# A change to a kernel

A Trainium2 kernel in Tile for eight cores. Each change is traced through the code before it is run; then its result is given, and at the end why.

## The inputs

From the reference program:

~~~python
kernel_name = 'mk_rec_standalone_d1_rec_9885f0'
~~~

The reference program's inputs, by name, type and shape, before any split over the cores:

~~~text
r_inputs: bfloat16 [4096, 201, 64]
L0_rec_att_bn_gamma: bfloat16 [192]
L0_rec_att_bn_beta: bfloat16 [192]
L0_rec_att_bn_mean: bfloat16 [192]
L0_rec_att_bn_var: bfloat16 [192]
L0_rec_att_W1: bfloat16 [192, 128]
L0_rec_att_b1: bfloat16 [128]
L0_rec_att_W2: bfloat16 [128, 64]
L0_rec_att_b2: bfloat16 [64]
L0_rec_att_W3: bfloat16 [64, 1]
L0_rec_att_b3: bfloat16 [1]
L0_rec_din_bn_gamma: bfloat16 [128]
L0_rec_din_bn_beta: bfloat16 [128]
L0_rec_din_bn_mean: bfloat16 [128]
L0_rec_din_bn_var: bfloat16 [128]
L0_rec_din_W1: bfloat16 [128, 200]
L0_rec_din_b1: bfloat16 [200]
L0_rec_din_W2: bfloat16 [200, 80]
L0_rec_din_b2: bfloat16 [80]
L0_rec_f_W: bfloat16 [80, 1]
L0_rec_f_b: bfloat16 [1]
~~~

## The kernel

This version passes the check below.

~~~python
import concourse.tile as tile
from concourse import bass, mybir
from concourse import dve_ops
BF = mybir.dt.bfloat16
F32 = mybir.dt.float32
ALU = mybir.AluOpType
ACTF = mybir.ActivationFunctionType
NB = 512
BLK = 32
NBLK = NB // BLK
SL = 50
IB = 25
NI = NBLK * IB
CH = 4
NCH = NI // CH
EPS = 0.001
SLOPE = 0.0003
def input_shard_spec():
    return {"r_inputs": (("core_a", "core_b", "hbm"), None, None)}
def kernel(tc, ins, outs):
    nc = tc.nc
    x = ins["r_inputs"]
    P = {k[len("L0_rec_"):]: v for k, v in ins.items() if k != "r_inputs"}
    out = outs[0]
    PE = mybir.EngineType.PE
    from contextlib import ExitStack
    with ExitStack() as es:
        es.enter_context(nc.allow_non_contiguous_dma(reason="small parameter vectors"))
        es.enter_context(nc.allow_low_precision(reason="bf16 activations"))
        cst = es.enter_context(tc.sbuf_pool(name="cst", bufs=1))
        xnp = es.enter_context(tc.sbuf_pool(name="xn", bufs=NBLK))
        xtp = es.enter_context(tc.sbuf_pool(name="xt", bufs=6))
        h1p = es.enter_context(tc.sbuf_pool(name="h1", bufs=4))
        h2p = es.enter_context(tc.sbuf_pool(name="h2", bufs=6))
        aip = es.enter_context(tc.sbuf_pool(name="ai", bufs=2))
        map_ = es.enter_context(tc.sbuf_pool(name="ma", bufs=2))
        pl1 = es.enter_context(tc.psum_pool(name="pl1", bufs=2))
        pl2 = es.enter_context(tc.psum_pool(name="pl2", bufs=2))
        pz = es.enter_context(tc.psum_pool(name="pz", bufs=1))
        pw = es.enter_context(tc.psum_pool(name="pw", bufs=1))
        news = cst.tile([128, 4, 64], BF, name="news")
        nc.scalar.dma_start(out=news[:], in_=x[:, 200, :].rearrange("(n p) d -> p n d", p=128))
        w1 = cst.tile([64, 3, 128], BF, name="w1")
        nc.scalar.dma_start(out=w1[:], in_=P["att_W1"].rearrange("(c p) h -> p c h", p=64))
        av = cst.tile([64, 4, 3], BF, name="av")
        for q, n in enumerate(("gamma", "beta", "mean", "var")):
            eng = nc.scalar if q % 2 else nc.gpsimd
            eng.dma_start(out=av[:, q, :], in_=P["att_bn_" + n].rearrange("(c p) -> p c", p=64))
        b1 = cst.tile([128, 1], BF, name="b1")
        nc.gpsimd.dma_start(out=b1[:], in_=P["att_b1"].rearrange("(p o) -> p o", o=1))
        w2 = cst.tile([128, 64], BF, name="w2")
        nc.scalar.dma_start(out=w2[:], in_=P["att_W2"][:, :])
        b2 = cst.tile([128, 1], BF, name="b2")
        w3 = cst.tile([128, 2], BF, name="w3")
        nc.vector.memset(w3[:], 0.0)
        for r in range(2):
            nc.gpsimd.dma_start(out=b2[r * 64:(r + 1) * 64, :], in_=P["att_b2"].rearrange("(p o) -> p o", o=1))
            nc.gpsimd.dma_start(out=w3[r * 64:(r + 1) * 64, r:r + 1], in_=P["att_W3"][:, :])
        b3 = cst.tile([128, 1], BF, name="b3")
        nc.gpsimd.dma_start(out=b3[:], in_=P["att_b3"].rearrange("(o q) -> o q", o=1).to_broadcast([128, 1]))
        xn, xt = [None] * NBLK, [None] * NBLK
        def load(k):
            t = xnp.tile([128, SL * 64], BF, name="xn")
            nc.sync.dma_start(
                out=t[:], in_=x[k * BLK:(k + 1) * BLK, 0:200, :].rearrange("b (j s) d -> b j (s d)", j=4))
            xn[k] = t
        def flip(k):
            t = xtp.tile([128, IB, 128], BF, name="xt")
            nc.sync.dma_start_transpose(out=t[:], in_=xn[k][:])
            xt[k] = t
        load(0)
        load(1)
        ident = cst.tile([128, 128], BF, name="ident")
        nc.gpsimd.memset(ident[:], 1.0)
        nc.gpsimd.affine_select(out=ident[:], in_=ident[:], compare_op=ALU.is_equal, fill=0.0, base=0,
                                pattern=[[-1, 128]], channel_multiplier=1)
        mask = cst.tile([128, BLK], BF, name="mask")
        nc.gpsimd.memset(mask[:], 1.0)
        nc.gpsimd.affine_select(out=mask[:], in_=mask[:], compare_op=ALU.is_ge, fill=0.0, base=0,
                                pattern=[[-4, BLK]], channel_multiplier=1)
        nc.gpsimd.affine_select(out=mask[:], in_=mask[:], compare_op=ALU.is_ge, fill=0.0, base=3,
                                pattern=[[4, BLK]], channel_multiplier=-1)
        i32 = cst.tile([128, 32], F32, name="i32")
        nc.vector.tensor_reduce(out=i32[:], in_=ident[:].rearrange("p (q b) -> p b q", q=4), op=ALU.add,
                                axis=mybir.AxisListType.X)
        ind = cst.tile([128, CH, 32, 4], BF, name="ind")
        for i in range(CH):
            nc.vector.tensor_copy(out=ind[:, i, :, :], in_=i32[:].unsqueeze(2).to_broadcast([128, 32, 4]))
        half = cst.tile([128, 3], F32, name="half")
        nc.gpsimd.memset(half[:], -0.5)
        ve = cst.tile([64, 3], F32, name="ve")
        nc.gpsimd.tensor_scalar(out=ve[:], in0=av[:, 3, :], scalar1=EPS, scalar2=1.0, op0=ALU.add, op1=ALU.mult)
        sc = cst.tile([64, 3], F32, name="sc")
        nc.gpsimd.tensor_tensor(out=sc[:], in0=ve[:], in1=half[0:64, :], op=ALU.pow)
        nc.vector.tensor_mul(out=sc[:], in0=sc[:], in1=av[:, 0, :])
        sh = cst.tile([64, 3], F32, name="sh")
        nc.vector.tensor_mul(out=sh[:], in0=sc[:], in1=av[:, 2, :])
        nc.vector.tensor_sub(out=sh[:], in0=av[:, 1, :], in1=sh[:])
        w1f = cst.tile([64, 3, 128], F32, name="w1f")
        nc.vector.tensor_copy(out=w1f[:], in_=w1[:])
        ws_ = cst.tile([64, 3, 128], F32, name="ws_")
        for c in range(3):
            nc.vector.tensor_scalar(out=ws_[:, c, :], in0=w1f[:, c, :], scalar1=sc[:, c:c + 1], scalar2=None, op0=ALU.mult)
        aw = cst.tile([128, 128], BF, name="aw")
        bw = cst.tile([64, 128], BF, name="bw")
        nc.vector.tensor_sub(out=aw[0:64, :], in0=ws_[:, 0, :], in1=ws_[:, 1, :])
        nc.vector.tensor_add(out=bw[:], in0=ws_[:, 1, :], in1=ws_[:, 2, :])
        nc.gpsimd.dma_start(out=aw[64:128, :], in_=aw[0:64, :])
        b2f = cst.tile([128, 1], F32, name="b2f")
        nc.vector.tensor_copy(out=b2f[:], in_=b2[:])
        b3f = cst.tile([128, 1], F32, name="b3f")
        nc.vector.tensor_copy(out=b3f[:], in_=b3[:])
        newst = cst.tile([64, NB], BF, name="newst")
        pn = pl2.tile([64, NB], BF, name="p2")
        for n in range(4):
            nc.tensor.transpose(pn[:, n * 128:(n + 1) * 128], news[:, n, :], ident[:])
        nc.vector.tensor_copy(out=newst[:], in_=pn[:])
        pc0 = pz.tile([128, 1], F32, name="z")
        for c in range(3):
            nc.tensor.matmul(pc0[:], w1f[:, c, :], sh[:, c:c + 1], start=c == 0, stop=c == 2)
        const = cst.tile([128, 1], F32, name="const")
        nc.vector.tensor_add(out=const[:], in0=pc0[:], in1=b1[:])
        pc = pl2.tile([128, NB], F32, name="p2")
        nc.tensor.matmul(pc[:], bw[:], newst[:], start=True, stop=True)
        cc = cst.tile([128, NB], F32, name="cc")
        nc.vector.tensor_scalar(out=cc[:], in0=pc[:], scalar1=const[:, 0:1], scalar2=None, op0=ALU.add)
        ccx = cst.tile([128, NBLK, BLK, 4], F32, name="ccx")
        for k in range(NBLK):
            (nc.vector if k < 2 else nc.gpsimd).tensor_copy(
                out=ccx[:, k, :, :], in_=cc[:, k * BLK:(k + 1) * BLK].unsqueeze(2).to_broadcast([128, BLK, 4]))
        chl = cst.tile([128, NBLK, 4, BLK], BF, name="chl")
        ccv = cc[:].rearrange("h (k b) -> h k b", b=BLK)
        for r in range(2):
            nc.vector.tensor_copy(out=chl[:, :, 2 * r, :], in_=ccv)
            nc.vector.tensor_sub(out=chl[:, :, 2 * r + 1, :], in0=ccv, in1=chl[:, :, 2 * r, :])
        ce = cst.tile([128, NBLK, 128], BF, name="ce")
        for g in range(2):
            pe_ = pl1.tile([128, 8, 128], BF, name="p1")
            for k in range(8):
                nc.tensor.transpose(pe_[:, k, :], chl[:, g * 8 + k, :, :].rearrange("h a b -> h (a b)"), ident[:])
            nc.vector.tensor_copy(out=ce[:, g * 8:(g + 1) * 8, :], in_=pe_[:])
        flip(0)
        for k in range(2, NBLK):
            load(k)
            flip(k - 1)
        flip(NBLK - 1)
        dv = cst.tile([64, 4, 2], BF, name="dv")
        for q, n in enumerate(("gamma", "beta", "mean", "var")):
            nc.gpsimd.dma_start(out=dv[:, q, :], in_=P["din_bn_" + n].rearrange("(c p) -> p c", p=64))
        d1 = cst.tile([64, 2, 200], BF, name="d1")
        nc.gpsimd.dma_start(out=d1[:], in_=P["din_W1"].rearrange("(c p) h -> p c h", p=64))
        db1 = cst.tile([100, 2], BF, name="db1")
        nc.gpsimd.dma_start(out=db1[:], in_=P["din_b1"].rearrange("(c p) -> p c", p=100))
        d2 = cst.tile([100, 2, 80], BF, name="d2")
        nc.gpsimd.dma_start(out=d2[:], in_=P["din_W2"].rearrange("(c p) h -> p c h", p=100))
        db2 = cst.tile([80, 1], BF, name="db2")
        nc.gpsimd.dma_start(out=db2[:], in_=P["din_b2"].rearrange("(p o) -> p o", o=1))
        fw = cst.tile([80, 1], BF, name="fw")
        nc.gpsimd.dma_start(out=fw[:], in_=P["f_W"][:, :])
        fb = cst.tile([1, 1], BF, name="fb")
        nc.gpsimd.dma_start(out=fb[:], in_=P["f_b"].rearrange("(p o) -> p o", o=1))
        dve_ = cst.tile([64, 2], F32, name="dve_")
        nc.gpsimd.tensor_scalar(out=dve_[:], in0=dv[:, 3, :], scalar1=EPS, scalar2=1.0, op0=ALU.add, op1=ALU.mult)
        dsc = cst.tile([64, 2], F32, name="dsc")
        nc.gpsimd.tensor_tensor(out=dsc[:], in0=dve_[:], in1=half[0:64, 0:2], op=ALU.pow)
        nc.gpsimd.tensor_mul(out=dsc[:], in0=dsc[:], in1=dv[:, 0, :])
        dsh = cst.tile([64, 2], F32, name="dsh")
        nc.gpsimd.tensor_mul(out=dsh[:], in0=dsc[:], in1=dv[:, 2, :])
        nc.gpsimd.tensor_sub(out=dsh[:], in0=dv[:, 1, :], in1=dsh[:])
        d1f = cst.tile([64, 2, 200], F32, name="d1f")
        nc.gpsimd.tensor_copy(out=d1f[:], in_=d1[:])
        du = cst.tile([128, 200], BF, name="du")
        dn = cst.tile([64, 200], BF, name="dn")
        nc.gpsimd.tensor_scalar(out=du[0:64, :], in0=d1[:, 0, :], scalar1=dsc[:, 0:1], scalar2=1.0, op0=ALU.mult, op1=ALU.mult)
        nc.gpsimd.tensor_scalar(out=dn[:], in0=d1[:, 1, :], scalar1=dsc[:, 1:2], scalar2=1.0, op0=ALU.mult, op1=ALU.mult)
        nc.gpsimd.dma_start(out=du[64:128, :], in_=du[0:64, :])
        ust = cst.tile([128, NB], BF, name="ust")
        h1s, h2s = {}, {}
        zt, mas, wst = {}, {}, {}
        def segs(c):
            i = c * CH
            while i < (c + 1) * CH:
                k = i // IB
                e = min((c + 1) * CH, (k + 1) * IB)
                yield k, i - k * IB, e - i, i - c * CH
                i = e
        def l1(c):
            p = pl1.tile([128, 2, CH * 128], F32, name="p1")
            onact = c % 3 == 2
            for k, i0, n, o in segs(c):
                for r in range(2):
                    rs = slice(r * 64, (r + 1) * 64)
                    dst = p[:, r, o * 128:(o + n) * 128]
                    nc.tensor.matmul(dst, aw[rs, :], xt[k][rs, i0:i0 + n, :], start=True, stop=not onact)
                if onact:
                    for r in range(2):
                        rs = slice(r * 64, (r + 1) * 64)
                        dst = p[:, r, o * 128:(o + n) * 128]
                        nc.tensor.matmul(dst, ce[rs, k, :], ind[rs, 0:n, :, :], start=False, stop=True)
            h = h1p.tile([128, 2, CH * 128], BF, name="h1")
            if onact:
                nc.scalar.activation(out=h[:], in_=p[:], func=ACTF.Relu)
            else:
                for k, i0, n, o in segs(c):
                    sl = slice(o * 128, (o + n) * 128)
                    ss = list(segs(c))
                    rr = [slice(0, 2)] if len(ss) == 1 else [slice(0, 1), slice(1, 2)]
                    for r in rr:
                        m = (r.stop - r.start) * n
                        nc.vector.custom_op(
                            dve_ops.TENSOR_ADD_SAT,
                            out=h[:, r, sl].rearrange("p r (i q) -> p (r i) q", q=128),
                            in0=p[:, r, sl].rearrange("p r (i q) -> p (r i) q", q=128),
                            in1=ccx[:, k, :, :].rearrange("h b j -> h (b j)").unsqueeze(1).to_broadcast([128, m, 128]),
                            s0=3.4028234663852886e38, s1=0.0)
            h1s[c] = h
        def l2(c):
            p = pl2.tile([128, CH * 128], F32, name="p2")
            for r in range(2):
                nc.tensor.matmul(p[r * 64:(r + 1) * 64, :], w2[:], h1s[c][:, r, :], start=True, stop=True)
            h = h2p.tile([128, CH * 128], BF, name="h2")
            nc.scalar.activation(out=h[:], in_=p[:], func=ACTF.Relu, bias=b2f[:, 0:1])
            h2s[c] = h
        def l3(gi):
            k, i = divmod(gi, IB)
            c, o = divmod(gi, CH)
            if i == 0:
                zt[k] = pz.tile([128, SL], F32, name="z")
            nc.tensor.matmul(zt[k][:, 2 * i:2 * i + 2], h2s[c][:, o * 128:(o + 1) * 128], w3[:], start=True, stop=True)
            if i == IB - 1:
                a = aip.tile([128, SL], F32, name="ai")
                nc.scalar.activation(out=a[:], in_=zt[k][:], func=ACTF.Sigmoid, bias=b3f[:, 0:1])
                m = map_.tile([128, SL, BLK], BF, name="ma")
                nc.gpsimd.tensor_tensor(out=m[:], in0=mask[:].unsqueeze(1).to_broadcast([128, SL, BLK]),
                                        in1=a[:].unsqueeze(2).to_broadcast([128, SL, BLK]), op=ALU.mult)
                mas[k] = m
        def wsum(k, i):
            if i == 0:
                wst[k] = pw.tile([128, 2, BLK], F32, name="w")
            w = wst[k]
            nc.tensor.matmul(w[:], xn[k][:, i * 128:(i + 1) * 128], mas[k][:, 2 * i:2 * i + 2, :],
                             start=i == 0, stop=i == IB - 1)
            if i == IB - 1:
                for r in range(2):
                    rs = slice(r * 64, (r + 1) * 64)
                    nc.vector.tensor_copy(out=ust[rs, k * BLK:(k + 1) * BLK], in_=w[rs, r, :])
        G = 2
        zp = wp = 0
        ready = {}
        rnd = 0
        with tc.manual_schedule(engines={PE, mybir.EngineType.Activation, mybir.EngineType.DVE}):
            while wp < NI:
                g = rnd * G
                for c in range(g, g + G):
                    if c < NCH:
                        l1(c)
                for c in range(g - G, g):
                    if 0 <= c < NCH:
                        l2(c)
                n = 0
                while zp < NI and zp // CH < g - G and n < 12:
                    l3(zp)
                    zp += 1
                    n += 1
                    if zp % IB == 0:
                        ready[zp // IB - 1] = rnd
                        break
                n = 0
                while wp < NI and ready.get(wp // IB, rnd) + 2 < rnd and n < 12:
                    wsum(*divmod(wp, IB))
                    wp += 1
                    n += 1
                    if wp % IB == 0:
                        break
                rnd += 1
        pb = pz.tile([100, 2], F32, name="z")
        for m in range(2):
            for c in range(2):
                nc.tensor.matmul(pb[:, m:m + 1], d1f[:, c, m * 100:(m + 1) * 100], dsh[:, c:c + 1], start=c == 0, stop=c == 1)
        bd1 = cst.tile([100, 2], F32, name="bd1")
        nc.vector.tensor_add(out=bd1[:], in0=pb[:], in1=db1[:])
        bd2 = cst.tile([80, 1], F32, name="bd2")
        nc.vector.tensor_copy(out=bd2[:], in_=db2[:])
        fbf = cst.tile([1, 1], F32, name="fbf")
        nc.vector.tensor_copy(out=fbf[:], in_=fb[:])
        a1 = cst.tile([100, 2, NB], BF, name="a1")
        t1 = cst.tile([100, 2, NB], F32, name="t1")
        for m in range(2):
            pd = pl2.tile([100, NB], F32, name="p2")
            ms = slice(m * 100, (m + 1) * 100)
            nc.tensor.matmul(pd[:], du[:, ms], ust[:], start=True, stop=False)
            nc.tensor.matmul(pd[:], dn[:, ms], newst[:], start=False, stop=True)
            nc.scalar.activation(out=t1[:, m, :], in_=pd[:], func=ACTF.Identity, bias=bd1[:, m:m + 1])
            nc.vector.scalar_tensor_tensor(out=a1[:, m, :], in0=t1[:, m, :], scalar=SLOPE, in1=t1[:, m, :],
                                           op0=ALU.mult, op1=ALU.max)
        pd2 = pw.tile([80, NB], F32, name="w")
        for m in range(2):
            nc.tensor.matmul(pd2[:], d2[:, m, :], a1[:, m, :], start=m == 0, stop=m == 1)
        t2 = cst.tile([80, NB], F32, name="t2")
        nc.scalar.activation(out=t2[:], in_=pd2[:], func=ACTF.Identity, bias=bd2[:, 0:1])
        a2 = cst.tile([80, NB], BF, name="a2")
        nc.vector.scalar_tensor_tensor(out=a2[:], in0=t2[:], scalar=SLOPE, in1=t2[:], op0=ALU.mult, op1=ALU.max)
        pd3 = pz.tile([1, NB], F32, name="z")
        nc.tensor.matmul(pd3[:], fw[:], a2[:], start=True, stop=True)
        y = cst.tile([1, NB], BF, name="y")
        nc.scalar.activation(out=y[:], in_=pd3[:], func=ACTF.Sigmoid, bias=fbf[:, 0:1])
        every = cst.tile([1, 8, NB], BF, name="every")
        with tc.collective(replica_groups=[list(range(8))], shared_outs=[every[:]], sems=1) as co:
            (recv,) = co.sems
            inc = co.remote_dma_broadcast_einops(every[:], y[:], remote_sem=recv, repeat="R p f -> S p R f")
            co.wait_inc(recv, inc, acquire=[every[:]])
        nc.sync.dma_start(out=out[:, :].rearrange("(p f) o -> p (f o)", p=1), in_=every[:].rearrange("p r f -> p (r f)"))
~~~

## The check

Each version is built for the chip and then run in the instruction-level simulator with its race detector on. The run must end, and the outputs must be finite and agree with the reference within bounds. A version can fail by a data race, a semaphore race, a deadlock, NaN or inf, wrong values, a read of memory that it has not written, or a refusal by the build. The simulator fills memory that was never written with NaN and refuses most reads of bytes that still belong to an earlier tile. Tile gives a tile its slot at its first write; tiles of one tag take their slots in the order in which the code first writes them, while other ready work may be reordered; a deadlock over slots is found when the kernel is built.

## Change 1, to the kernel above

~~~diff
--- before.py
+++ after.py
@@ -1,3 +1,4 @@
+from contextlib import ExitStack
 import concourse.tile as tile
 from concourse import bass, mybir
 from concourse import dve_ops
@@ -5,6 +6,7 @@
 F32 = mybir.dt.float32
 ALU = mybir.AluOpType
 ACTF = mybir.ActivationFunctionType
+ENG = mybir.EngineType
 NB = 512
 BLK = 32
 NBLK = NB // BLK
@@ -13,156 +15,183 @@
 NI = NBLK * IB
 CH = 4
 NCH = NI // CH
+G = 2
 EPS = 0.001
 SLOPE = 0.0003
+XTB = 7
+BIG = 3.4028234663852886e38
 def input_shard_spec():
     return {"r_inputs": (("core_a", "core_b", "hbm"), None, None)}
+def col(v):
+    return v.rearrange("(p o) -> p o", o=1)
 def kernel(tc, ins, outs):
     nc = tc.nc
     x = ins["r_inputs"]
     P = {k[len("L0_rec_"):]: v for k, v in ins.items() if k != "r_inputs"}
     out = outs[0]
-    PE = mybir.EngineType.PE
-    from contextlib import ExitStack
     with ExitStack() as es:
         es.enter_context(nc.allow_non_contiguous_dma(reason="small parameter vectors"))
         es.enter_context(nc.allow_low_precision(reason="bf16 activations"))
         cst = es.enter_context(tc.sbuf_pool(name="cst", bufs=1))
         xnp = es.enter_context(tc.sbuf_pool(name="xn", bufs=NBLK))
-        xtp = es.enter_context(tc.sbuf_pool(name="xt", bufs=6))
-        h1p = es.enter_context(tc.sbuf_pool(name="h1", bufs=4))
-        h2p = es.enter_context(tc.sbuf_pool(name="h2", bufs=6))
+        xtp = es.enter_context(tc.sbuf_pool(name="xt", bufs=XTB))
+        h1p = es.enter_context(tc.sbuf_pool(name="h1", bufs=5))
+        h2p = es.enter_context(tc.sbuf_pool(name="h2", bufs=4))
         aip = es.enter_context(tc.sbuf_pool(name="ai", bufs=2))
-        map_ = es.enter_context(tc.sbuf_pool(name="ma", bufs=2))
-        pl1 = es.enter_context(tc.psum_pool(name="pl1", bufs=2))
-        pl2 = es.enter_context(tc.psum_pool(name="pl2", bufs=2))
-        pz = es.enter_context(tc.psum_pool(name="pz", bufs=1))
-        pw = es.enter_context(tc.psum_pool(name="pw", bufs=1))
+        map_ = es.enter_context(tc.sbuf_pool(name="ma", bufs=3))
+        psp = es.enter_context(tc.psum_pool(name="psp", bufs=1))
+        p1 = psp.tile([128, 4, 512], F32, name="p1")
+        p2 = psp.tile([128, 2, 512], F32, name="p2")
+        zw = psp.tile([128, 2, 512], F32, name="zw")
+        xn, xt = [None] * NBLK, [None] * NBLK
+        def xsrc(k):
+            return x[k * BLK:(k + 1) * BLK, 0:200, :].rearrange("b (j s) d -> b j (s d)", j=4)
+        xt[0] = xtp.tile([128, IB, 128], BF, name="xt")
+        xn[0] = xnp.tile([128, SL * 64], BF, name="xn")
+        cuts = [0, 8, 16, 25]
+        for a, b in zip(cuts, cuts[1:]):
+            nc.sync.dma_start(out=xn[0][:, a * 128:b * 128], in_=xsrc(0)[:, :, a * 128:b * 128])
+        def load(k):
+            xn[k] = xnp.tile([128, SL * 64], BF, name="xn")
+            nc.sync.dma_start(out=xn[k][:], in_=xsrc(k))
+        def flip(k):
+            xt[k] = xtp.tile([128, IB, 128], BF, name="xt")
+            nc.sync.dma_start_transpose(out=xt[k][:], in_=xn[k][:])
+        vr = cst.tile([4, 192], BF, name="vr")
+        w1 = cst.tile([128, 3, 128], BF, name="w1")
         news = cst.tile([128, 4, 64], BF, name="news")
+        nc.scalar.dma_start(out=vr[3:4, :], in_=P["att_bn_var"].rearrange("(o p) -> o p", o=1))
+        nc.gpsimd.dma_start(out=vr[0:1, :], in_=P["att_bn_gamma"].rearrange("(o p) -> o p", o=1))
+        nc.scalar.dma_start(out=w1[0:64], in_=P["att_W1"].rearrange("(c p) h -> p c h", p=64))
+        nc.gpsimd.dma_start(out=vr[1:2, :], in_=P["att_bn_beta"].rearrange("(o p) -> o p", o=1))
+        nc.scalar.dma_start(out=w1[64:128], in_=P["att_W1"].rearrange("(c p) h -> p c h", p=64))
+        nc.gpsimd.dma_start(out=vr[2:3, :], in_=P["att_bn_mean"].rearrange("(o p) -> o p", o=1))
         nc.scalar.dma_start(out=news[:], in_=x[:, 200, :].rearrange("(n p) d -> p n d", p=128))
-        w1 = cst.tile([64, 3, 128], BF, name="w1")
-        nc.scalar.dma_start(out=w1[:], in_=P["att_W1"].rearrange("(c p) h -> p c h", p=64))
-        av = cst.tile([64, 4, 3], BF, name="av")
-        for q, n in enumerate(("gamma", "beta", "mean", "var")):
-            eng = nc.scalar if q % 2 else nc.gpsimd
-            eng.dma_start(out=av[:, q, :], in_=P["att_bn_" + n].rearrange("(c p) -> p c", p=64))
+        nc.scalar.preload_act_table_set("sigmoid_and_others")
+        load(1)
+        load(2)
         b1 = cst.tile([128, 1], BF, name="b1")
-        nc.gpsimd.dma_start(out=b1[:], in_=P["att_b1"].rearrange("(p o) -> p o", o=1))
+        nc.scalar.dma_start(out=b1[:], in_=col(P["att_b1"]))
         w2 = cst.tile([128, 64], BF, name="w2")
         nc.scalar.dma_start(out=w2[:], in_=P["att_W2"][:, :])
         b2 = cst.tile([128, 1], BF, name="b2")
-        w3 = cst.tile([128, 2], BF, name="w3")
-        nc.vector.memset(w3[:], 0.0)
+        w3 = cst.tile([128, 1], BF, name="w3")
         for r in range(2):
-            nc.gpsimd.dma_start(out=b2[r * 64:(r + 1) * 64, :], in_=P["att_b2"].rearrange("(p o) -> p o", o=1))
-            nc.gpsimd.dma_start(out=w3[r * 64:(r + 1) * 64, r:r + 1], in_=P["att_W3"][:, :])
+            nc.scalar.dma_start(out=b2[r * 64:(r + 1) * 64, :], in_=col(P["att_b2"]))
+            nc.scalar.dma_start(out=w3[r * 64:(r + 1) * 64, :], in_=P["att_W3"][:, :])
         b3 = cst.tile([128, 1], BF, name="b3")
-        nc.gpsimd.dma_start(out=b3[:], in_=P["att_b3"].rearrange("(o q) -> o q", o=1).to_broadcast([128, 1]))
-        xn, xt = [None] * NBLK, [None] * NBLK
-        def load(k):
-            t = xnp.tile([128, SL * 64], BF, name="xn")
-            nc.sync.dma_start(
-                out=t[:], in_=x[k * BLK:(k + 1) * BLK, 0:200, :].rearrange("b (j s) d -> b j (s d)", j=4))
-            xn[k] = t
-        def flip(k):
-            t = xtp.tile([128, IB, 128], BF, name="xt")
-            nc.sync.dma_start_transpose(out=t[:], in_=xn[k][:])
-            xt[k] = t
-        load(0)
-        load(1)
+        nc.scalar.dma_start(out=b3[:], in_=P["att_b3"].rearrange("(o q) -> o q", o=1).to_broadcast([128, 1]))
+        flip(1)
+        for k in range(3, XTB):
+            load(k)
+            flip(k - 1)
         ident = cst.tile([128, 128], BF, name="ident")
-        nc.gpsimd.memset(ident[:], 1.0)
+        nc.vector.memset(ident[:], 1.0)
         nc.gpsimd.affine_select(out=ident[:], in_=ident[:], compare_op=ALU.is_equal, fill=0.0, base=0,
                                 pattern=[[-1, 128]], channel_multiplier=1)
-        mask = cst.tile([128, BLK], BF, name="mask")
-        nc.gpsimd.memset(mask[:], 1.0)
-        nc.gpsimd.affine_select(out=mask[:], in_=mask[:], compare_op=ALU.is_ge, fill=0.0, base=0,
-                                pattern=[[-4, BLK]], channel_multiplier=1)
-        nc.gpsimd.affine_select(out=mask[:], in_=mask[:], compare_op=ALU.is_ge, fill=0.0, base=3,
-                                pattern=[[4, BLK]], channel_multiplier=-1)
+        half = cst.tile([128, 3], F32, name="half")
+        nc.vector.memset(half[:], -0.5)
+        mask = cst.tile([128, 16], BF, name="mask")
+        nc.vector.memset(mask[:], 1.0)
+        for q, (a, b) in enumerate(zip(cuts, cuts[1:])):
+            for (c0, c1, bank, eng) in ((a, min(b, a + 8), q, q % 2), (a + 8, b, 3, 1)):
+                if c1 <= c0:
+                    continue
+                pt = p1[:, bank, :].bitcast(BF).rearrange("p (i q) -> p i q", q=128)
+                for i in range(c0, c1):
+                    nc.tensor.transpose(pt[:, i - c0, :], xn[0][:, i * 128:(i + 1) * 128], ident[:])
+                if eng:
+                    nc.scalar.copy(out=xt[0][:, c0:c1, :], in_=pt[:, 0:c1 - c0, :])
+                else:
+                    nc.vector.tensor_copy(out=xt[0][:, c0:c1, :], in_=pt[:, 0:c1 - c0, :])
+        pv = zw[:, 0, 0:64].bitcast(BF)
+        for c in range(3):
+            for r in range(2):
+                nc.tensor.transpose(pv[r * 64:(r + 1) * 64, 4 * c:4 * c + 4], vr[:, c * 64:(c + 1) * 64],
+                                    ident[0:4, 0:4])
+        av = cst.tile([128, 3, 4], F32, name="av")
+        nc.vector.tensor_copy(out=av[:], in_=pv[:, 0:12].rearrange("p (c q) -> p c q", q=4))
+        ve = cst.tile([128, 3], F32, name="ve")
+        nc.vector.tensor_scalar(out=ve[:], in0=av[:, :, 3], scalar1=EPS, scalar2=None, op0=ALU.add)
+        sc = cst.tile([128, 3], F32, name="sc")
+        nc.gpsimd.tensor_tensor(out=sc[:], in0=ve[:], in1=half[:], op=ALU.pow)
+        nc.vector.tensor_mul(out=sc[:], in0=sc[:], in1=av[:, :, 0])
+        tb = cst.tile([128, 128], F32, name="tb")
+        nc.vector.tensor_scalar(out=tb[:], in0=w1[:, 1, :], scalar1=sc[:, 1:2], scalar2=None, op0=ALU.mult)
+        aw = cst.tile([128, 128], BF, name="aw")
+        nc.vector.scalar_tensor_tensor(out=aw[:], in0=w1[:, 0, :], scalar=sc[:, 0:1], in1=tb[:], op0=ALU.mult, op1=ALU.subtract)
+        bw = cst.tile([64, 128], BF, name="bw")
+        nc.vector.scalar_tensor_tensor(out=bw[:], in0=w1[0:64, 2, :], scalar=sc[0:64, 2:3], in1=tb[0:64, :], op0=ALU.mult, op1=ALU.add)
+        sh = cst.tile([128, 3], F32, name="sh")
+        nc.vector.tensor_mul(out=sh[:], in0=sc[:], in1=av[:, :, 2])
+        nc.vector.tensor_sub(out=sh[:], in0=av[:, :, 1], in1=sh[:])
+        w1f = cst.tile([64, 3, 128], F32, name="w1f")
+        nc.gpsimd.tensor_copy(out=w1f[:], in_=w1[0:64])
+        newst = cst.tile([64, NB], BF, name="newst")
+        pn = p2[0:64, 0, 0:256].bitcast(BF)
+        for n in range(4):
+            nc.tensor.transpose(pn[:, n * 128:(n + 1) * 128], news[:, n, :], ident[:])
+        nc.vector.tensor_copy(out=newst[:], in_=pn)
+        pc0 = zw[:, 1, 0:1]
+        for c in range(3):
+            nc.tensor.matmul(pc0, w1f[:, c, :], sh[0:64, c:c + 1], start=c == 0, stop=c == 2)
+        const = cst.tile([128, 1], F32, name="const")
+        nc.vector.tensor_add(out=const[:], in0=pc0, in1=b1[:])
+        pc = p2[:, 1, :]
+        nc.tensor.matmul(pc, bw[:], newst[:], start=True, stop=True)
+        ccx = cst.tile([128, NBLK, BLK, 4], F32, name="ccx")
+        pcv = pc.rearrange("h (k b) -> h k b", b=BLK)
+        nc.vector.tensor_scalar(out=ccx[:, 0], in0=pcv[:, 0, :].unsqueeze(2).to_broadcast([128, BLK, 4]),
+                                scalar1=const[:, 0:1], scalar2=None, op0=ALU.add)
+        nc.scalar.activation(out=ccx[:, 1:].rearrange("h k b j -> h (k b) j"),
+                             in_=pc[:, BLK:].unsqueeze(2).to_broadcast([128, NB - BLK, 4]),
+                             func=ACTF.Identity, bias=const[:, 0:1])
+        chl = cst.tile([128, NBLK, 4, BLK], BF, name="chl")
+        ce = cst.tile([128, NBLK, 128], BF, name="ce")
+        for q, (a, b) in enumerate(((0, 1), (1, 8), (8, 16))):
+            v = nc.vector if q == 0 else nc.gpsimd
+            for r in range(2):
+                v.tensor_copy(out=chl[:, a:b, 2 * r, :], in_=ccx[:, a:b, :, 0])
+                v.tensor_sub(out=chl[:, a:b, 2 * r + 1, :], in0=ccx[:, a:b, :, 0], in1=chl[:, a:b, 2 * r, :])
+            pe_ = zw[:, q % 2, :].bitcast(BF).rearrange("p (k h) -> p k h", h=128)
+            for k in range(a, b):
+                nc.tensor.transpose(pe_[:, k - a, :], chl[:, k].rearrange("h a b -> h (a b)"), ident[:])
+            (nc.vector.tensor_copy if q == 0 else nc.scalar.copy)(out=ce[:, a:b, :], in_=pe_[:, 0:b - a, :])
         i32 = cst.tile([128, 32], F32, name="i32")
         nc.vector.tensor_reduce(out=i32[:], in_=ident[:].rearrange("p (q b) -> p b q", q=4), op=ALU.add,
                                 axis=mybir.AxisListType.X)
         ind = cst.tile([128, CH, 32, 4], BF, name="ind")
         for i in range(CH):
-            nc.vector.tensor_copy(out=ind[:, i, :, :], in_=i32[:].unsqueeze(2).to_broadcast([128, 32, 4]))
-        half = cst.tile([128, 3], F32, name="half")
-        nc.gpsimd.memset(half[:], -0.5)
-        ve = cst.tile([64, 3], F32, name="ve")
-        nc.gpsimd.tensor_scalar(out=ve[:], in0=av[:, 3, :], scalar1=EPS, scalar2=1.0, op0=ALU.add, op1=ALU.mult)
-        sc = cst.tile([64, 3], F32, name="sc")
-        nc.gpsimd.tensor_tensor(out=sc[:], in0=ve[:], in1=half[0:64, :], op=ALU.pow)
-        nc.vector.tensor_mul(out=sc[:], in0=sc[:], in1=av[:, 0, :])
-        sh = cst.tile([64, 3], F32, name="sh")
-        nc.vector.tensor_mul(out=sh[:], in0=sc[:], in1=av[:, 2, :])
-        nc.vector.tensor_sub(out=sh[:], in0=av[:, 1, :], in1=sh[:])
-        w1f = cst.tile([64, 3, 128], F32, name="w1f")
-        nc.vector.tensor_copy(out=w1f[:], in_=w1[:])
-        ws_ = cst.tile([64, 3, 128], F32, name="ws_")
-        for c in range(3):
-            nc.vector.tensor_scalar(out=ws_[:, c, :], in0=w1f[:, c, :], scalar1=sc[:, c:c + 1], scalar2=None, op0=ALU.mult)
-        aw = cst.tile([128, 128], BF, name="aw")
-        bw = cst.tile([64, 128], BF, name="bw")
-        nc.vector.tensor_sub(out=aw[0:64, :], in0=ws_[:, 0, :], in1=ws_[:, 1, :])
-        nc.vector.tensor_add(out=bw[:], in0=ws_[:, 1, :], in1=ws_[:, 2, :])
-        nc.gpsimd.dma_start(out=aw[64:128, :], in_=aw[0:64, :])
+            nc.gpsimd.tensor_copy(out=ind[:, i, :, :], in_=i32[:].unsqueeze(2).to_broadcast([128, 32, 4]))
+        for r in range(2):
+            m = mask[r * 64:(r + 1) * 64, :]
+            nc.gpsimd.affine_select(out=m, in_=m, compare_op=ALU.is_ge, fill=0.0, base=0,
+                                    pattern=[[-4, 16]], channel_multiplier=1)
+            nc.gpsimd.affine_select(out=m, in_=m, compare_op=ALU.is_ge, fill=0.0, base=3,
+                                    pattern=[[4, 16]], channel_multiplier=-1)
         b2f = cst.tile([128, 1], F32, name="b2f")
-        nc.vector.tensor_copy(out=b2f[:], in_=b2[:])
+        nc.gpsimd.tensor_copy(out=b2f[:], in_=b2[:])
         b3f = cst.tile([128, 1], F32, name="b3f")
-        nc.vector.tensor_copy(out=b3f[:], in_=b3[:])
-        newst = cst.tile([64, NB], BF, name="newst")
-        pn = pl2.tile([64, NB], BF, name="p2")
-        for n in range(4):
-            nc.tensor.transpose(pn[:, n * 128:(n + 1) * 128], news[:, n, :], ident[:])
-        nc.vector.tensor_copy(out=newst[:], in_=pn[:])
-        pc0 = pz.tile([128, 1], F32, name="z")
-        for c in range(3):
-            nc.tensor.matmul(pc0[:], w1f[:, c, :], sh[:, c:c + 1], start=c == 0, stop=c == 2)
-        const = cst.tile([128, 1], F32, name="const")
-        nc.vector.tensor_add(out=const[:], in0=pc0[:], in1=b1[:])
-        pc = pl2.tile([128, NB], F32, name="p2")
-        nc.tensor.matmul(pc[:], bw[:], newst[:], start=True, stop=True)
-        cc = cst.tile([128, NB], F32, name="cc")
-        nc.vector.tensor_scalar(out=cc[:], in0=pc[:], scalar1=const[:, 0:1], scalar2=None, op0=ALU.add)
-        ccx = cst.tile([128, NBLK, BLK, 4], F32, name="ccx")
-        for k in range(NBLK):
-            (nc.vector if k < 2 else nc.gpsimd).tensor_copy(
-                out=ccx[:, k, :, :], in_=cc[:, k * BLK:(k + 1) * BLK].unsqueeze(2).to_broadcast([128, BLK, 4]))
-        chl = cst.tile([128, NBLK, 4, BLK], BF, name="chl")
-        ccv = cc[:].rearrange("h (k b) -> h k b", b=BLK)
-        for r in range(2):
-            nc.vector.tensor_copy(out=chl[:, :, 2 * r, :], in_=ccv)
-            nc.vector.tensor_sub(out=chl[:, :, 2 * r + 1, :], in0=ccv, in1=chl[:, :, 2 * r, :])
-        ce = cst.tile([128, NBLK, 128], BF, name="ce")
-        for g in range(2):
-            pe_ = pl1.tile([128, 8, 128], BF, name="p1")
-            for k in range(8):
-                nc.tensor.transpose(pe_[:, k, :], chl[:, g * 8 + k, :, :].rearrange("h a b -> h (a b)"), ident[:])
-            nc.vector.tensor_copy(out=ce[:, g * 8:(g + 1) * 8, :], in_=pe_[:])
-        flip(0)
-        for k in range(2, NBLK):
-            load(k)
-            flip(k - 1)
-        flip(NBLK - 1)
+        nc.gpsimd.tensor_copy(out=b3f[:], in_=b3[:])
         dv = cst.tile([64, 4, 2], BF, name="dv")
         for q, n in enumerate(("gamma", "beta", "mean", "var")):
             nc.gpsimd.dma_start(out=dv[:, q, :], in_=P["din_bn_" + n].rearrange("(c p) -> p c", p=64))
         d1 = cst.tile([64, 2, 200], BF, name="d1")
         nc.gpsimd.dma_start(out=d1[:], in_=P["din_W1"].rearrange("(c p) h -> p c h", p=64))
-        db1 = cst.tile([100, 2], BF, name="db1")
-        nc.gpsimd.dma_start(out=db1[:], in_=P["din_b1"].rearrange("(c p) -> p c", p=100))
+        db1 = cst.tile([1, 200], BF, name="db1")
+        nc.gpsimd.dma_start(out=db1[:], in_=P["din_b1"].rearrange("(o p) -> o p", o=1))
         d2 = cst.tile([100, 2, 80], BF, name="d2")
         nc.gpsimd.dma_start(out=d2[:], in_=P["din_W2"].rearrange("(c p) h -> p c h", p=100))
-        db2 = cst.tile([80, 1], BF, name="db2")
-        nc.gpsimd.dma_start(out=db2[:], in_=P["din_b2"].rearrange("(p o) -> p o", o=1))
+        db2 = cst.tile([1, 80], BF, name="db2")
+        nc.gpsimd.dma_start(out=db2[:], in_=P["din_b2"].rearrange("(o p) -> o p", o=1))
         fw = cst.tile([80, 1], BF, name="fw")
         nc.gpsimd.dma_start(out=fw[:], in_=P["f_W"][:, :])
         fb = cst.tile([1, 1], BF, name="fb")
-        nc.gpsimd.dma_start(out=fb[:], in_=P["f_b"].rearrange("(p o) -> p o", o=1))
-        dve_ = cst.tile([64, 2], F32, name="dve_")
-        nc.gpsimd.tensor_scalar(out=dve_[:], in0=dv[:, 3, :], scalar1=EPS, scalar2=1.0, op0=ALU.add, op1=ALU.mult)
+        nc.gpsimd.dma_start(out=fb[:], in_=col(P["f_b"]))
+        dvv = cst.tile([64, 2], F32, name="dvv")
+        nc.gpsimd.tensor_scalar(out=dvv[:], in0=dv[:, 3, :], scalar1=EPS, scalar2=1.0, op0=ALU.add, op1=ALU.mult)
         dsc = cst.tile([64, 2], F32, name="dsc")
-        nc.gpsimd.tensor_tensor(out=dsc[:], in0=dve_[:], in1=half[0:64, 0:2], op=ALU.pow)
+        nc.gpsimd.tensor_tensor(out=dsc[:], in0=dvv[:], in1=half[0:64, 0:2], op=ALU.pow)
         nc.gpsimd.tensor_mul(out=dsc[:], in0=dsc[:], in1=dv[:, 0, :])
         dsh = cst.tile([64, 2], F32, name="dsh")
         nc.gpsimd.tensor_mul(out=dsh[:], in0=dsc[:], in1=dv[:, 2, :])
@@ -174,9 +203,13 @@
         nc.gpsimd.tensor_scalar(out=du[0:64, :], in0=d1[:, 0, :], scalar1=dsc[:, 0:1], scalar2=1.0, op0=ALU.mult, op1=ALU.mult)
         nc.gpsimd.tensor_scalar(out=dn[:], in0=d1[:, 1, :], scalar1=dsc[:, 1:2], scalar2=1.0, op0=ALU.mult, op1=ALU.mult)
         nc.gpsimd.dma_start(out=du[64:128, :], in_=du[0:64, :])
+        ones = cst.tile([1, NB], BF, name="ones")
+        nc.gpsimd.memset(ones[:], 1.0)
+        fbf = cst.tile([1, 1], F32, name="fbf")
+        nc.gpsimd.tensor_copy(out=fbf[:], in_=fb[:])
+        bd1 = cst.tile([1, 200], BF, name="bd1")
         ust = cst.tile([128, NB], BF, name="ust")
-        h1s, h2s = {}, {}
-        zt, mas, wst = {}, {}, {}
+        h1s, h2s, mas = {}, {}, {}
         def segs(c):
             i = c * CH
             while i < (c + 1) * CH:
@@ -185,125 +218,145 @@
                 yield k, i - k * IB, e - i, i - c * CH
                 i = e
         def l1(c):
-            p = pl1.tile([128, 2, CH * 128], F32, name="p1")
-            onact = c % 3 == 2
-            for k, i0, n, o in segs(c):
+            ss = list(segs(c))
+            act = {0: 1, 1: 0, 2: None}[c % 3]
+            pb = [p1[:, (c % 2) * 2 + r, :] for r in range(2)]
+            for k, i0, n, o in ss:
                 for r in range(2):
                     rs = slice(r * 64, (r + 1) * 64)
-                    dst = p[:, r, o * 128:(o + n) * 128]
-                    nc.tensor.matmul(dst, aw[rs, :], xt[k][rs, i0:i0 + n, :], start=True, stop=not onact)
-                if onact:
-                    for r in range(2):
-                        rs = slice(r * 64, (r + 1) * 64)
-                        dst = p[:, r, o * 128:(o + n) * 128]
-                        nc.tensor.matmul(dst, ce[rs, k, :], ind[rs, 0:n, :, :], start=False, stop=True)
+                    nc.tensor.matmul(pb[r][:, o * 128:(o + n) * 128], aw[rs, :], xt[k][rs, i0:i0 + n, :],
+                                     start=True, stop=act != r)
+                if act is not None:
+                    rs = slice(act * 64, (act + 1) * 64)
+                    nc.tensor.matmul(pb[act][:, o * 128:(o + n) * 128], ce[rs, k, :], ind[rs, 0:n, :, :],
+                                     start=False, stop=True)
             h = h1p.tile([128, 2, CH * 128], BF, name="h1")
-            if onact:
-                nc.scalar.activation(out=h[:], in_=p[:], func=ACTF.Relu)
-            else:
-                for k, i0, n, o in segs(c):
-                    sl = slice(o * 128, (o + n) * 128)
-                    ss = list(segs(c))
-                    rr = [slice(0, 2)] if len(ss) == 1 else [slice(0, 1), slice(1, 2)]
-                    for r in rr:
-                        m = (r.stop - r.start) * n
-                        nc.vector.custom_op(
-                            dve_ops.TENSOR_ADD_SAT,
-                            out=h[:, r, sl].rearrange("p r (i q) -> p (r i) q", q=128),
-                            in0=p[:, r, sl].rearrange("p r (i q) -> p (r i) q", q=128),
-                            in1=ccx[:, k, :, :].rearrange("h b j -> h (b j)").unsqueeze(1).to_broadcast([128, m, 128]),
-                            s0=3.4028234663852886e38, s1=0.0)
             h1s[c] = h
-        def l2(c):
-            p = pl2.tile([128, CH * 128], F32, name="p2")
-            for r in range(2):
-                nc.tensor.matmul(p[r * 64:(r + 1) * 64, :], w2[:], h1s[c][:, r, :], start=True, stop=True)
-            h = h2p.tile([128, CH * 128], BF, name="h2")
-            nc.scalar.activation(out=h[:], in_=p[:], func=ACTF.Relu, bias=b2f[:, 0:1])
-            h2s[c] = h
+            def addrelu(o_ap, i_ap, k, n):
+                nc.vector.custom_op(
+                    dve_ops.TENSOR_ADD_SAT,
+                    out=o_ap.rearrange("p (i q) -> p i q", q=128), in0=i_ap.rearrange("p (i q) -> p i q", q=128),
+                    in1=ccx[:, k].rearrange("h b j -> h (b j)").unsqueeze(1).to_broadcast([128, n, 128]),
+                    s0=BIG, s1=0.0)
+            if act is None and len(ss) == 1:
+                b0 = (c % 2) * 2
+                addrelu(h[:].rearrange("p r f -> p (r f)"), p1[:, b0:b0 + 2, :].rearrange("p r f -> p (r f)"),
+                        ss[0][0], 2 * CH)
+                return
+            for r in range(2):
+                if act == r:
+                    nc.scalar.activation(out=h[:, r, :], in_=pb[r], func=ACTF.Relu)
+                else:
+                    for k, i0, n, o in ss:
+                        sl = slice(o * 128, (o + n) * 128)
+                        addrelu(h[:, r, sl], pb[r][:, sl], k, n)
+        def l2(cs):
+            for q, c in enumerate(cs):
+                for r in range(2):
+                    nc.tensor.matmul(p2[r * 64:(r + 1) * 64, q, :], w2[:], h1s[c][:, r, :], start=True, stop=True)
+            h = h2p.tile([128, G, CH * 128], BF, name="h2")
+            nc.scalar.activation(out=h[:, 0:len(cs), :], in_=p2[:, 0:len(cs), :], func=ACTF.Relu, bias=b2f[:, 0:1])
+            for q, c in enumerate(cs):
+                h2s[c] = h[:, q, :]
         def l3(gi):
             k, i = divmod(gi, IB)
             c, o = divmod(gi, CH)
-            if i == 0:
-                zt[k] = pz.tile([128, SL], F32, name="z")
-            nc.tensor.matmul(zt[k][:, 2 * i:2 * i + 2], h2s[c][:, o * 128:(o + 1) * 128], w3[:], start=True, stop=True)
+            for r in range(2):
+                rs = slice(r * 64, (r + 1) * 64)
+                nc.tensor.matmul(zw[:, r, i:i + 1], h2s[c][rs, o * 128:(o + 1) * 128], w3[rs, :],
+                                 start=i == 0, stop=True, skip_group_check=True)
             if i == IB - 1:
-                a = aip.tile([128, SL], F32, name="ai")
-                nc.scalar.activation(out=a[:], in_=zt[k][:], func=ACTF.Sigmoid, bias=b3f[:, 0:1])
-                m = map_.tile([128, SL, BLK], BF, name="ma")
-                nc.gpsimd.tensor_tensor(out=m[:], in0=mask[:].unsqueeze(1).to_broadcast([128, SL, BLK]),
-                                        in1=a[:].unsqueeze(2).to_broadcast([128, SL, BLK]), op=ALU.mult)
+                a = aip.tile([128, IB, 2], F32, name="ai")
+                nc.scalar.activation(out=a[:].rearrange("p i r -> p r i"), in_=zw[:, :, 0:IB], func=ACTF.Sigmoid,
+                                     bias=b3f[:, 0:1])
+                m = map_.tile([128, SL, 16], BF, name="ma")
+                v = nc.vector if k == NBLK - 1 else nc.gpsimd
+                v.tensor_tensor(out=m[:], in0=mask[:].unsqueeze(1).to_broadcast([128, SL, 16]),
+                                in1=a[:].rearrange("p i r -> p (i r)").unsqueeze(2).to_broadcast([128, SL, 16]),
+                                op=ALU.mult)
                 mas[k] = m
         def wsum(k, i):
-            if i == 0:
-                wst[k] = pw.tile([128, 2, BLK], F32, name="w")
-            w = wst[k]
-            nc.tensor.matmul(w[:], xn[k][:, i * 128:(i + 1) * 128], mas[k][:, 2 * i:2 * i + 2, :],
-                             start=i == 0, stop=i == IB - 1)
+            for r in range(2):
+                rs = slice(r * 64, (r + 1) * 64)
+                nc.tensor.matmul(zw[:, r, 64:96], xn[k][rs, i * 128:(i + 1) * 128],
+                                 mas[k][rs, 2 * i:2 * i + 2, :],
+                                 start=i == 0 and k == NBLK - 1, stop=i == IB - 1, skip_group_check=True)
             if i == IB - 1:
                 for r in range(2):
                     rs = slice(r * 64, (r + 1) * 64)
-                    nc.vector.tensor_copy(out=ust[rs, k * BLK:(k + 1) * BLK], in_=w[rs, r, :])
-        G = 2
+                    nc.vector.tensor_copy(
+                        out=ust[rs, k * BLK:(k + 1) * BLK].rearrange("d (r b) -> d r b", r=2),
+                        in_=zw[rs, :, 64 + 16 * r:80 + 16 * r])
+        a1 = cst.tile([100, 2, NB], BF, name="a1")
+        t1 = cst.tile([100, 2, NB], F32, name="t1")
+        a2 = cst.tile([80, NB], BF, name="a2")
+        y = cst.tile([1, NB], BF, name="y")
+        def din_bias():
+            for c in range(2):
+                nc.tensor.matmul(p1[0:1, 3, 0:200], dsh[:, c:c + 1], d1f[:, c, :], start=c == 0, stop=c == 1)
+            nc.vector.tensor_add(out=bd1[:], in0=p1[0:1, 3, 0:200], in1=db1[:])
+        def din(lo, hi):
+            s, n = slice(lo, hi), hi - lo
+            for m in range(2):
+                ms = slice(m * 100, (m + 1) * 100)
+                pd = p1[0:100, m, 0:n]
+                nc.tensor.matmul(pd, bd1[:, ms], ones[:, s], start=True, stop=False)
+                nc.tensor.matmul(pd, dn[:, ms], newst[:, s], start=False, stop=False)
+                nc.tensor.matmul(pd, du[:, ms], ust[:, s], start=False, stop=True)
+            pd = p1[0:100, 0:2, 0:n]
+            nc.vector.tensor_scalar(out=t1[:, :, s], in0=pd, scalar1=SLOPE, scalar2=None, op0=ALU.mult)
+            nc.vector.tensor_tensor(out=a1[:, :, s], in0=pd, in1=t1[:, :, s], op=ALU.max)
+            pd = p1[0:80, 2, 0:n]
+            nc.tensor.matmul(pd, db2[:], ones[:, s], start=True, stop=False)
+            for m in range(2):
+                nc.tensor.matmul(pd, d2[:, m, :], a1[:, m, s], start=False, stop=m == 1)
+            nc.vector.tensor_scalar(out=t1[0:80, 0, s], in0=pd, scalar1=SLOPE, scalar2=None, op0=ALU.mult)
+            nc.vector.tensor_tensor(out=a2[:, s], in0=pd, in1=t1[0:80, 0, s], op=ALU.max)
+            nc.tensor.matmul(p1[0:1, 3, 0:n], fw[:], a2[:, s], start=True, stop=True)
+            nc.scalar.activation(out=y[:, s], in_=p1[0:1, 3, 0:n], func=ACTF.Sigmoid, bias=fbf[:, 0:1])
         zp = wp = 0
         ready = {}
         rnd = 0
-        with tc.manual_schedule(engines={PE, mybir.EngineType.Activation, mybir.EngineType.DVE}):
+        biased = False
+        flipped = XTB - 1
+        with tc.manual_schedule(engines={ENG.PE, ENG.Activation, ENG.DVE}):
             while wp < NI:
                 g = rnd * G
-                for c in range(g, g + G):
-                    if c < NCH:
-                        l1(c)
-                for c in range(g - G, g):
-                    if 0 <= c < NCH:
-                        l2(c)
+                while flipped < min(NBLK, (g * CH) // IB + XTB):
+                    if flipped + 1 < NBLK:
+                        load(flipped + 1)
+                    flip(flipped)
+                    flipped += 1
+                for c in range(g, min(g + G, NCH)):
+                    l1(c)
+                cs = [c for c in range(g - G, g) if 0 <= c < NCH]
+                if cs:
+                    l2(cs)
+                if g >= NCH and not biased:
+                    din_bias()
+                    biased = True
+                n = 0
+                while wp < NI and ready.get(wp // IB, rnd) + 1 < rnd and n < 12:
+                    wsum(*divmod(wp, IB))
+                    wp += 1
+                    n += 1
+                    if wp % IB == 0:
+                        if wp == NI - IB:
+                            assert biased
+                            din(0, NB - BLK)
+                        break
                 n = 0
                 while zp < NI and zp // CH < g - G and n < 12:
+                    if zp % IB == 0 and wp < (zp // IB - 1) * IB:
+                        break
                     l3(zp)
                     zp += 1
                     n += 1
                     if zp % IB == 0:
                         ready[zp // IB - 1] = rnd
                         break
-                n = 0
-                while wp < NI and ready.get(wp // IB, rnd) + 2 < rnd and n < 12:
-                    wsum(*divmod(wp, IB))
-                    wp += 1
-                    n += 1
-                    if wp % IB == 0:
-                        break
                 rnd += 1
-        pb = pz.tile([100, 2], F32, name="z")
-        for m in range(2):
-            for c in range(2):
-                nc.tensor.matmul(pb[:, m:m + 1], d1f[:, c, m * 100:(m + 1) * 100], dsh[:, c:c + 1], start=c == 0, stop=c == 1)
-        bd1 = cst.tile([100, 2], F32, name="bd1")
-        nc.vector.tensor_add(out=bd1[:], in0=pb[:], in1=db1[:])
-        bd2 = cst.tile([80, 1], F32, name="bd2")
-        nc.vector.tensor_copy(out=bd2[:], in_=db2[:])
-        fbf = cst.tile([1, 1], F32, name="fbf")
-        nc.vector.tensor_copy(out=fbf[:], in_=fb[:])
-        a1 = cst.tile([100, 2, NB], BF, name="a1")
-        t1 = cst.tile([100, 2, NB], F32, name="t1")
-        for m in range(2):
-            pd = pl2.tile([100, NB], F32, name="p2")
-            ms = slice(m * 100, (m + 1) * 100)
-            nc.tensor.matmul(pd[:], du[:, ms], ust[:], start=True, stop=False)
-            nc.tensor.matmul(pd[:], dn[:, ms], newst[:], start=False, stop=True)
-            nc.scalar.activation(out=t1[:, m, :], in_=pd[:], func=ACTF.Identity, bias=bd1[:, m:m + 1])
-            nc.vector.scalar_tensor_tensor(out=a1[:, m, :], in0=t1[:, m, :], scalar=SLOPE, in1=t1[:, m, :],
-                                           op0=ALU.mult, op1=ALU.max)
-        pd2 = pw.tile([80, NB], F32, name="w")
-        for m in range(2):
-            nc.tensor.matmul(pd2[:], d2[:, m, :], a1[:, m, :], start=m == 0, stop=m == 1)
-        t2 = cst.tile([80, NB], F32, name="t2")
-        nc.scalar.activation(out=t2[:], in_=pd2[:], func=ACTF.Identity, bias=bd2[:, 0:1])
-        a2 = cst.tile([80, NB], BF, name="a2")
-        nc.vector.scalar_tensor_tensor(out=a2[:], in0=t2[:], scalar=SLOPE, in1=t2[:], op0=ALU.mult, op1=ALU.max)
-        pd3 = pz.tile([1, NB], F32, name="z")
-        nc.tensor.matmul(pd3[:], fw[:], a2[:], start=True, stop=True)
-        y = cst.tile([1, NB], BF, name="y")
-        nc.scalar.activation(out=y[:], in_=pd3[:], func=ACTF.Sigmoid, bias=fbf[:, 0:1])
+            din(NB - BLK, NB)
         every = cst.tile([1, 8, NB], BF, name="every")
         with tc.collective(replica_groups=[list(range(8))], shared_outs=[every[:]], sems=1) as co:
             (recv,) = co.sems
~~~

### Trace

1. Hunks in order.
   - Header: `XTB = 7`, `G = 2`, `BIG`, helper `col`.
   - Pools: `xt` 6→7, `h1` 4→5, `h2` 6→4 (but each tile now `[128, G, 512]`), `ma` 2→3 (now 16 wide). Four PSUM pools become `p1` (4 banks), `p2` (2) and `zw` (2).
   - Block 0: loaded in three cuts and transposed on the PE into `xt[0]`; other blocks still use `flip`.
   - Parameters: rows in `vr`, transposed into `zw`; `w1` duplicated on 128 partitions; `cc`, `ws_` and `t2` removed; `tb`, `ones` and `vr` added.
   - `l1`, `l2`, `l3`, `wsum`: fixed PSUM banks, scores and weighted sums share `zw`.
   - Tail: `din(lo, hi)` run twice, bias by a K=1 matmul.

2. PSUM space. `p1` is 4×512 fp32, `p2` and `zw` 2×512 each: 8 banks of 2 KiB. This is exactly the 8 banks that the Trainium skill's PSUM page gives. It fits.

3. Block 0 transposes. `cuts = [0, 8, 16, 25]` gives columns 0–7 to bank 0, 8–15 to bank 1, 16–23 to bank 2, and 24 to bank 3. A bf16 view of a bank has 1024 elements, 8×128, so no bank overflows. Each copy writes `xt[0][:, c0:c1, :]`, and the ranges cover 0–24. All of `xt[0]` has a writer.

4. Does `flip` run ahead of its slots? Blocks 1–5 are flipped up front. In round 0, `flipped` is 6 < 7, so block 6 is flipped: seven tiles with `xt[0]`. Block 7 is flipped at `(g*CH)//IB == 1`, first at g=8 (round 4). By then chunks 0–7, images 0–31, have been written in program order, so every reader of `xt[0]` has been issued. `load(flipped + 1)` precedes its `flip`. No cycle.

5. Do scores and weighted sums corrupt each other in `zw`? `l3` starts with `start=i == 0`; `wsum` uses `start=i == 0 and k == NBLK - 1`. So `wsum(k)` for k<15 needs `l3(k+1, 0)` to clear the bank's bits before it, and no other clear during it.
   - By hand: `l3` reaches 8, 16, 24 in rounds 2–4 and 25 in round 5, so `ready[0]=5`.
   - Round 6: `l3` 25→37, clearing the bits. Round 7: `wsum` wp=12. Round 8: wp=24, zp=50, `ready[1]=8`. Round 9: wp=25, then `l3(2,0)`.
   - Middle: round 30 has wp=200, zp=225, `ready[8]=30`; round 31 runs no `wsum` (31<31 is false) but `l3` 225→237; round 32 begins `wsum(8)`.
   - End: `ready[14]=48`, `wsum(14)` in rounds 50–52; `ready[15]=51`, block 15 in rounds 53–55 with its own start.
   The gate `wp < (zp // IB - 1) * IB` prevents a clear in mid-sum. A first-matmul clear covers the bank on the written quadrants, and M=128 writes all four, as the Trainium skill's PSUM page states. This closes.

6. Row tiles: in `l3` and `wsum`, r=0 uses rows 0–63 and bank 0, r=1 rows 64–127 and bank 1. `l1` also separates r by bank. No two row tiles share a bank. Different engines on one bank are serialized by the dependency tracking.

7. `h2` slots: four tiles of two chunks. Round R's `l2` needs images below 8R−32 consumed. Availability in round R−1 is 8R−16, and the hand run never lags by more than 7. No slot cycle. `h1` has four tiles live against five slots. `ma` has at most three live.

8. `wsum` layout: output `[128, 2, 16]` for image half r; evacuation takes columns `64 + 16 * r` on partitions `rs` for both banks, the matching parity. It gives 32 columns per block. The upper mask half is selected on a partition slice, with a base that assumes the channel index starts at the slice. The printed lines do not show that rule, and it would only matter for values.

9. `din`: the assert at wp=375 is reached in round 52, while `biased` becomes true in round 50 (g=100). The DVE `tensor_tensor` has one PSUM input, `pd`, and one SBUF input. `ones`, `bd1` and `db2` are written first. It closes.

10. SBUF space: does the sum still fit? The limit is 224−16 KiB, about 208 KiB or 212992 bytes per partition, by the Trainium skill's SBUF page. Small tiles are taken as padded to 32 bytes. Tiles with few partitions still reserve their bytes on all 128.
    - Old pools: xn 102400, xt 38400, h1 8192, h2 6144, ai 448, ma 6400 = 161984. Old `cst` adds to about 49664. Total 211648: it fits with 1344 to spare, which agrees with the version passing.
    - New pools: xn 16×6400 = 102400, xt 7×6400 = 44800, h1 5×2048 = 10240, h2 4×2048 = 8192, ai 448, ma 3×1600 = 4800. Sum 170880, which is 8896 more.

11. New `cst`, one slot per name:
    - `ccx` 8192, `chl` 4096, `ce` 4096, `every` 8192, `t1` 4096, `a1` 2048: 30720.
    - `ind`, `newst`, `ones`, `ust`, `a2`, `y`: 6×1024 = 6144 → 36864.
    - `w1f` 1536, `d1f` 1600, `w1` 768, `d1` 800, `news` 512, `tb` 512: 5728 → 42592.
    - `vr` 384, `db1`, `bd1`, `du`, `dn` 4×416, `d2` 320, `db2` 160: 2528 → 45120.
    - `ident`, `aw`, `bw` 768, `w2` and `i32` 256: → 46144.
    - `av` 64 and nineteen 32-byte tiles, 608: → 46816.
    Compared with the old constants, `cc` 2048, `ws_` 1536 and `t2` 2048 went (5632), while `ones` 1024, `tb` 512, `vr` 384, and wider bias rows came. Net saving is about 2.8 KiB.

12. Total: 170880 + 46816 = 217696 bytes. This is 4704 above 212992. Without any padding the small tiles give back well under 1 KiB, so the excess remains. Could slots be shared? All pools are opened in the same `ExitStack` and stay open to the end, and each `cst` tile has its own name and hence its own slot. Nothing printed frees or overlaps them.

13. Weighing. The ordering, bits and slot counts close. The riskiest semantic access, `wsum` without a start, is closed by the order of rounds traced in step 5 together with the gate. The space sum is met first, at build, on every schedule: the extra `xt`, `h1` and `h2` bytes outgrow the removed constants. The residual doubt is the exact usable limit of the allocator. The forecast is that the build refuses the kernel for lack of SBUF space.

Verdict before the run: the build refuses it (chance of passing: 24 in 100).

### Result

The version was refused by the build.

~~~text
ValueError: Not enough space for pool "ai" with 0.4375 kb per partition, max_allocated=0 in MemoryType.SB. There was 0.375 kb per partition left
Pool allocated at kernel.py:50
~~~

## Trying a fix

Steps 10 to 12 found this fault. The message leaves 0.375 kb before pool "ai", which asks 0.4375 kb, and "ma" still needs 4800 bytes, so 4864 bytes are missing. `XTB = 7` bought a 6400-byte slot; `XTB = 6` alone supplies enough.

~~~diff
--- before.py
+++ after.py
@@ -19,5 +19,5 @@
 EPS = 0.001
 SLOPE = 0.0003
-XTB = 7
+XTB = 6
 BIG = 3.4028234663852886e38
 def input_shard_spec():
~~~

After the patch 6784 bytes stand before "ai"; "ai" and "ma" take 5248, which leaves 1536. Blocks 1 to 5 and `xt[0]` fill the six slots. Block 6 is flipped at g=8, after chunks 0 to 7 have issued every reader of `xt[0]`, and each later block keeps that spacing. What remains is a fault hidden behind the space error, such as the sliced mask select or the shared `zw` banks. Chance of passing: 76 in 100.

The patched version passed the check.

The run confirms that dropping the seventh `xt` slot clears the space error and exposes no second fault; the patched version was not run on a chip. The patch cures the fault for the check: it lets the build place every pool. It gives up only the extra slot: block 6 is flipped in round 4 and no longer in round 0. Another place to save is `every`, whose 8192 bytes stay reserved although it serves only the last output.

## Why change 1 failed

Every pool here stays open to the end, so its slots times its padded tile bytes add to the constants. The sum must not exceed the usable SBUF per partition, about 208 KiB by the Trainium skill's SBUF page. The kernel before the change kept under that limit by having six `xt` slots and smaller `h1` and `h2` pools.

On a chip. The build refuses this version, so no program exists and nothing reaches a chip.

The trace in hindsight. The forecast was right. Steps 10 to 12 decided it by summing the pools. Step 6's "No two row tiles share a bank" says too much: `din_bias` writes bank 3 of `p1` from rows 0–63, and `l1` writes that bank from rows 64–127. It does no harm, because `l2` stands between them in the PE's order and waits for `h1s[99]`, which is made from that bank.

Step 12's "4704 above 212992" rests on an approximate limit. By that sum 544 bytes should have remained before `ai`, 160 more than the message reports. Likely 160 bytes are reserved by something not printed; the excess is then 4864, and if the old kernel reserves the same bytes, its spare was 1184 and not step 10's 1344. Step 13 left that doubt open, and the message settles that the kernel does not fit.

Step 8 left the half-mask rule open, since the printed lines do not show it. The patched version keeps the half-mask lines and passed, which settles the values in the simulator.

To carry over. When a change adds slots to pools with large tiles, add up every pool's slots times padded tile bytes together with all constants, and compare with the usable SBUF per partition. When the old total sits within about a kilobyte of the limit, one more 6400-byte slot needs a saving elsewhere of at least 6400 bytes less what is still spare.
